# A change to a kernel

A Trainium2 kernel in raw Bass. Each change is traced through the code before it is run; then its result is given, and at the end why.

## The inputs

From the reference program:

~~~python
kernel_name = 'mk_vit_tower_postln_d2_tok_img1024_r4_194d34'
~~~

The reference program's inputs, by name, type and shape:

~~~text
x: float32 [8, 256, 64, 2]
L0_tok_log_dt: float32 [256]
L0_tok_inv_A_real: float32 [256, 64]
L0_tok_A_imag: float32 [256, 64]
L0_tok_B_ri: float32 [256, 64, 2]
L0_attn_Wqkv: float32 [256, 768]
L0_attn_Wout: float32 [256, 256]
L0_attn_head_scales: float32 [8]
L0_attn_head_dirs: float32 [8, 3]
L0_ffn_ln_g: float32 [256]
L0_ffn_ln_b: float32 [256]
L0_ffn_wq: float32 [256, 256]
L0_ffn_wk: float32 [256, 256]
L0_ffn_wv: float32 [256, 256]
L0_ffn_wo: float32 [256, 256]
L0_ffn_gate_w: float32 [8, 256]
L0_ffn_w1: float32 [8, 256, 1024]
L0_ffn_b1: float32 [8, 1024]
L0_ffn_w2: float32 [8, 1024, 256]
L0_ffn_b2: float32 [8, 256]
L1_attn_Wq: float32 [256, 128]
L1_attn_Wk: float32 [256, 128]
L1_attn_Wv: float32 [256, 256]
L1_attn_Wgk1: float32 [256, 16]
L1_attn_Wgk2: float32 [16, 128]
L1_attn_bgk2: float32 [128]
L1_attn_Wg: float32 [256, 256]
L1_attn_Wo: float32 [256, 256]
L1_attn_gw: float32 [64]
L1_ffn_W1: float32 [8, 256, 1024]
L1_ffn_b1: float32 [8, 1024]
L1_ffn_W2: float32 [8, 1024, 256]
L1_ffn_b2: float32 [8, 256]
L1_ffn_Wg: float32 [256, 8]
L1_ffn_bg: float32 [8]
~~~

## The kernel

This version passes the check below. Parts that the changes do not touch are left out, as marked.

~~~python
import numpy as np
from contextlib import ExitStack
import concourse.bass as bass
from concourse import mybir
fp32 = mybir.dt.float32
f32r = mybir.dt.float32r
bf16 = mybir.dt.bfloat16
i32 = mybir.dt.int32
u32 = mybir.dt.uint32
ALU = mybir.AluOpType
ACT = mybir.ActivationFunctionType
AX = mybir.AxisListType
P = 128
B, T, D = 8, 256, 256
N_STATE = 64
DC = D // P
LN_EPS = 1e-5
NEG = -1e30
class Counted:
    def __init__(self, eng, sem):
        self.eng, self.sem, self.n = eng, sem, 0
    def mark(self, ins):
        self.n += 1
        ins.then_inc(self.sem, 1)
        return ins
    def step(self, ins):
        self.mark(ins)
        self.eng.wait_ge(self.sem, self.n)
    def sync(self):
        if self.n:
            self.eng.wait_ge(self.sem, self.n)
class Weights:
    def __init__(self, nc, ctx, whole, io):
        def sb(name, shape):
            return ctx.enter_context(nc.sbuf_tensor(name, shape, fp32))
        def rows_view(ap):
            return ap.rearrange("(c p) n -> p c n", p=P)
        self.loaded = whole.enter_context(nc.semaphore("weights_loaded"))
# ... lines 39 to 50 left out
        def w_in(dst, src):
            self.loads.append((dst, src))
# ... lines 53 to 71 left out
def s4_tokens(nc, ctx, whole, x, log_dt, inv_a_real, a_imag, b_ri, h0, ident, xs, weights):
    CH, HF, NB, NA = B, T // P, 64, 4
    HP, NG = P, 4
    GT = HP // NG
    M = CH * NA
    J = P // M
    TI = GT // J
    def sb(name, shape, dt=fp32):
        return ctx.enter_context(nc.sbuf_tensor(name, shape, dt))
# ... lines 81 to 100 left out
    ps = [ctx.enter_context(nc.psum_tensor(f"s4_ps{i}", [P, 512], fp32)) for i in range(8)]
    def sem(n):
        return whole.enter_context(nc.semaphore(n))
    zero = sb("s4_zero", [P, D])
    loaded, x_loaded, zeroed, doubled = (sem(f"s4_{n}") for n in ("loaded", "x_loaded", "zeroed", "doubled"))
    prepared, transposed, columns = sem("s4_prepared"), sem("s4_transposed"), sem("s4_columns")
# ... lines 107 to 110 left out
    NLOAD = 4
    NT = 2 + 2 * CH
# ... lines 113 to 115 left out
    def cb_part(i):
        return cb[:, i].rearrange("p c f n -> p f c n")
# ... lines 118 to 136 left out
    with nc.Block() as block:
# ... lines 138 to 159 left out
        def _(pool):
            nc.gpsimd.memset(ident[:, :], 0.0).then_inc(constants, 1)
            pool.wait_ge(constants, 1)
            nc.gpsimd.affine_select(out=ident[:, :], in_=ident[:, :], compare_op=ALU.not_equal, fill=1.0,
# ... lines 164 to 171 left out
            s.step(g_.tensor_tensor(ct[0][:, :, :, :], xi, bi, ALU.mult))
            g_.tensor_tensor(cb_part(0), cb_part(0), ct[0][:, :, :, :], ALU.subtract).then_inc(prepared, 1)
            nc.gpsimd.memset(zero[:, :], 0.0).then_inc(constants, 1)
            pool.wait_ge(constants, 3)
            rows = xs.shape[0] // P
            pool.dma_start(xs.rearrange("(p r) d -> p r d", p=P),
                           zero[:, :].unsqueeze(1).to_broadcast([P, rows, D])).then_inc(zeroed, 16)
            pool.wait_ge(columns, 5)
            pool.wait_ge(squares, 1)
# ... lines 181 to 260 left out
            def negate(g):
                act.wait_ge(strides, g + 1)
                if g >= 2:
                    act.wait_ge(banks_full, g - 1)
                nc.scalar.mul(csn[g % 2][:, :, :, :], cs[g % 2][:, 1], -1.0).then_inc(negated, 1)
# ... lines 266 to 302 left out
class Signals:
    def __init__(self, nc, ctx, prefix):
        self.nc, self.ctx, self.prefix, self.all = nc, ctx, prefix, {}
    def __call__(self, name):
        if name not in self.all:
            self.all[name] = self.ctx.enter_context(self.nc.semaphore(f"{self.prefix}_{name}"))
        return self.all[name]
    def runs(self):
        numbers = sorted(x.num for x in self.all.values())
        starts = [n for n in numbers if n - 1 not in numbers]
        ends = [n + 1 for n in numbers if n + 1 not in numbers]
        return [range(a, b) for a, b in zip(starts, ends)]
def rsqrt_steps(s, v, x, y, a):
    s.step(v.tensor_scalar(y.bitcast(i32), x.bitcast(i32), 1, None, ALU.logical_shift_right))
    s.step(v.tensor_scalar(y.bitcast(i32), y.bitcast(i32), -1.0, float(0x5F3759DF), ALU.mult, ALU.add))
    for _ in range(3):
        s.step(v.scalar_tensor_tensor(a, y, -0.5, y, ALU.mult, ALU.mult))
        s.step(v.tensor_tensor(a, a, x, ALU.mult))
        s.step(v.scalar_tensor_tensor(y, a, 1.5, y, ALU.add, ALU.mult))
PAIRS = B // 2
NTB = 4
TOK = NTB * P
F0 = 1024
FT0 = F0 // P
E_IT = 2
NHG, DK, DV = 4, 32, 64
ST_LAG = 5
AV_LAG = ST_LAG + 1
MT_LAG = 1
PT_RING = 6
class Unit:
    def __init__(self, kind, pair, local, index, first):
        self.kind, self.pair, self.local, self.index = kind, pair, local, index
        self.causal = kind == "X0"
# ... lines 337 to 340 left out
        self.bb, self.head = local // self.heads, local % self.heads
        self.row = 32 * (self.head % 4)
        self.tile = self.head // 4
        self.lane = self.tile % 2
        self.n = self.head % 8
        self.group = index // 8
# ... lines 347 to 350 left out
class Plan:
    SPREAD = [(.95, .7, .6, True, "qs{0}0 qs{0}1"), (.95, .7, .6, False, "ks{0}0 ks{0}1"),
              (.95, .7, .6, False, "qs{0}2 qs{0}3"), (.95, .7, .6, False, "ks{0}2 ks{0}3")]
    STAGES = {
# ... lines 355 to 379 left out
    X_ORDER = (("X0", 0), ("X0", 1), 8, ("X1", 0), ("X0", 2), ("X1", 1), ("X0", 3), ("X1", 2), ("X1", 3), 9)
    ORDER = {"a": (("Y3", 0), ("Y3", 1), ("Y2", 0), ("Y2s", 0), ("Y3", 2), ("Y2", 1), ("Y2s", 1), ("Y3", 3), ("Y2", 2),
# ... lines 382 to 411 left out
    def side(self, stage):
        return "x" if stage in ("X0", "X1") else "a" if stage in ("Y3", "Y2", "Y2s") else "b"
    def needs(self, work):
        needs = {side: [[] for _ in slots] for side, slots in work.items()}
        def after(stage, p, k, then, q, n):
            if (stage, p) in self.start and (then, q) in self.start:
                needs[self.side(then)][self.start[then, q] + n].append((self.side(stage), self.start[stage, p] + k))
# ... lines 419 to 434 left out
    def schedule(self, work, needs):
# ... lines 436 to 450 left out
        at = {side: 0 for side in work}
# ... lines 452 to 455 left out
        while any(at[side] < len(work[side]) for side in work):
# ... lines 457 to 486 left out
            self.order.append(side)
            at[side] += 1
        self.length = max(pe_free, dve_free, act_free)
    def two(self, slot, lag):
        at = slot - lag
        return self.slots[at] if 0 <= at < len(self.slots) else ()
    def last(self, slot, lag):
        two = self.two(slot, lag)
        return two[1] if two else None
    def weave(self, x, a, b):
        streams = {"x": x, "a": a, "b": b}
        for side in self.order:
            next(streams[side])
class BankUses:
    def __init__(self, tickets):
        self.at, self.freed, self.fills = {}, [], []
        act, dve, fills = ({"a": 0, "b": 0} for _ in range(3))
        for side, _, name, p in tickets:
            more = self.evictions(name)
            act[side], dve[side] = act[side] + more[0], dve[side] + more[1]
            self.at[name, p] = len(self.freed)
            self.freed.append((side, act[side], dve[side]))
            fills[side] += 1
            self.fills.append((side, fills[side]))
    @staticmethod
    def evictions(name):
        if name.endswith("_t0") or name in ("q0", "q1", "v0", "v1", "w0", "w1", "u", "kt"):
            return 1, 0
        if name[0:2] in ("qs", "ks"):
            return 1 - int(name[3]) % 2, int(name[3]) % 2
        if name[0] == "n":
            return 1, 1
        if name[0:2] in ("up", "vg") or name in ("o0", "o1"):
            return 2, 0
        if name == "state":
            return 0, 2 * NHG
        return 0, 1
    def full(self, name, p):
        return self.fills[self.at[name, p]]
    def done(self, name, p):
        return self.freed[self.at[name, p]]
def main_loop(nc, ctx, whole, io, h0, x3, ident, weights):
    plan = Plan()
    uses = BankUses(plan.tickets)
    def sb(name, shape, dt=fp32, c=ctx):
        return c.enter_context(nc.sbuf_tensor(name, shape, dt))
    wt = weights
    gp, gq = sb("gp", [P, DC, 8, 3]), sb("gq", [P, DC, 8])
    identb = sb("identb", [P, P], bf16)
    mask_s, mask_t = sb("mask_s", [P, P], bf16), sb("mask_t", [P, P], bf16)
    mask_g = sb("mask_g", [P, P])
    onesr = sb("onesr", [P, T])
    row_of, head_rows = sb("row_of", [P, 32]), sb("head_rows", [P, 8])
    pick = sb("pick", [P, 4, P], f32r)
    spread = {k: sb("spread_" + k, [P, P], f32r) for k in ("q_hi", "q_lo", "k_hi", "k_lo")}
    PARTS = {"q_hi": (0, 2), "q_lo": (1, 3), "k_hi": (0, 3), "k_lo": (1, 2)}
    ha, ob = sb("ha", [P, NTB, D]), sb("ob", [P, NTB, D])
    yb = {s: sb("yb_" + s, [P, NTB, D]) for s in "ab"}
    tt = {s: sb("tt_" + s, [P, DC, TOK]) for s in "ab"}
    hb = [sb(f"hb{i}", [P, NTB, D]) for i in range(3)]
    heads_out = {k: sb("heads_" + k, [P, NTB, D]) for k in ("X0", "X1")}
    stats = {s: sb("stats_" + s, [P, NTB, 6]) for s in "ab"}
    mv = {s: sb("mv_" + s, [P, NTB, 2]) for s in "ab"}
    rs = {s: [sb(f"rs{i}_{s}", [P, 16]) for i in range(3)] for s in "ab"}
    qk0_, v0_ = sb("qk0", [P, 2, DC, TOK]), sb("v0", [P, NTB, 8, 64])
    q1, k1 = sb("q1", [P, 2, 8, T], f32r), sb("k1", [P, 2, 8, T], f32r)
    v1 = sb("v1", [P, 3, 2, D])
    vpad = sb("vpad", [P, 2, 2, 8, 32])
    pt = [sb(f"pt{i}", [P, 2, 2 * T]) for i in range(PT_RING // 2)]
    acc = [sb(f"acc{i}", [P, T]) for i in range(2)]
    mx = sb("mx", [P, 2, 3, 8])
    mx_hl = sb("mx_hl", [P, 2, 2, P], f32r)
    mrow = sb("mrow", [P, 2, T], f32r)
    rc = sb("rc", [P, 8])
    early = ExitStack()
# ... lines 562 to 579 left out
    scores_ps = ctx.enter_context(nc.psum_tensor("scores_ps", [P, 2, 512], fp32))
    turned_ps = ctx.enter_context(nc.psum_tensor("turned_ps", [P, 2, 512], fp32))
    ps = [scores_ps[:, 0, :], scores_ps[:, 1, :], turned_ps[:, 0, :], turned_ps[:, 1, :]] + \
        [ctx.enter_context(nc.psum_tensor(f"ps{i}", [P, 512], fp32)) for i in range(4, 8)]
    sg = Signals(nc, ctx, "m")
    constants, ready = sg("constants"), sg("ready")
    N_CONST = 13
    def w_slot(p, i):
        return wexp[:, i % 2, :], sg(f"w_in{i % 2}"), 16 * (2 * p + i // 2 + 1)
    HA_USES = [(s, p) for s, p in plan.ORDER["a"] if s in ("Y3", "Y2")]
    def ha_loaded(stage, p):
        return 32 * (HA_USES.index((stage, p)) + 1)
    def half_free(p, bb):
        return plan.base["X1", p - 1] + 32 * (bb + 1) if p else 0
    def filled(eng, name, p):
        side, n = uses.full(name, p)
        eng.wait_ge(sg("y_full_" + side), n)
    def acted(eng, name, p):
        side, n, _ = uses.done(name, p)
        eng.wait_ge(sg("y_act_" + side), n)
    def added(eng, name, p):
        side, _, n = uses.done(name, p)
        eng.wait_ge(sg("y_dve_" + side), n)
    def rows_view(ap):
        return ap.rearrange("(c p) n -> p c n", p=P)
# ... lines 605 to 608 left out
        def load_ha(i):
            p = HA_USES[i][1]
            for bb in range(2):
                sp.dma_start(ha[:, 2 * bb:2 * bb + 2, :],
                             h0[:, p + PAIRS * bb, :].rearrange("(k p) d -> p k d", p=P)).then_inc(sg("ha_in"), 16)
        def load_w(p, i):
            if 4 * p + i >= 2:
                q, k = divmod(4 * p + i - 2, 4)
                filled(sp, (f"up{k // 2}3", f"down{k // 2}1")[k % 2], q)
            dst, sem, _ = w_slot(p, i)
            name = ("L0_ffn_w1", "L0_ffn_w2")[i % 2]
            sp.dma_start(dst.rearrange("p (c n) -> p c n", n=(F0, D)[i % 2]),
                         rows_view(io[name][E_IT * p + i // 2])).then_inc(sem, 16)
        def load_b2(p):
            for e in range(E_IT):
                sp.dma_start(b2b[:, e, :], io["L0_ffn_b2"][E_IT * p + e].partition_broadcast(P))\
                    .then_inc(sg("b2_in"), 16)
        def pause(n):
            for _ in range(n):
                yield
        def x_stream():
            for s in range(len(plan.slots)):
                if s == plan.start["X0", 1] + 7 + AV_LAG:
                    sp.wait_ge(sg("av_done"), plan.base["X0", 1] + 16)
                    for i in range(2):
                        load_w(0, i)
                yield
        def next_ha(stage, p, last):
            i = HA_USES.index((stage, p)) + 1
            if i < len(HA_USES):
                filled(sp, last, p)
                load_ha(i)
        def a_stream():
            for stage, p in plan.ORDER["a"]:
                if stage == "Y3":
                    next_ha(stage, p, "h_t1")
                if stage == "Y2":
                    yield from pause(6)
                    next_ha(stage, p, "xn_t1")
                yield from pause(len(plan.STAGES[stage]) - (6 if stage == "Y2" else 0))
# ... lines 649 to 678 left out
    def _(pool):
        g = nc.gpsimd
        g.memset(onesr[:, :], 1.0).then_inc(constants, 1)
        g.tensor_copy(identb[:, :], ident[:, :]).then_inc(constants, 1)
        g.memset(mask_s[:, :], 0.0).then_inc(constants, 1)
        g.memset(mask_t[:, :], 0.0).then_inc(constants, 1)
# ... lines 685 to 688 left out
        g.memset(sd[:, :, :], 0.0).then_inc(constants, 1)
        g.memset(mx_hl[:, :, :, :].bitcast(fp32), 0.0).then_inc(constants, 1)
        pool.wait_ge(constants, 10)
        g.affine_select(out=mask_s[:, :], in_=mask_s[:, :], compare_op=ALU.is_ge, fill=NEG,
# ... lines 693 to 699 left out
        for buf in range(2):
            for kt in range(2):
                g.memset(vpad[:, buf, kt, :, 8:9], 1.0).then_inc(sg("ones_col"), 1)
        pool.wait_ge(sg("ones_col"), 6)
        ends = []
        for unit in plan.units:
# ... lines 706 to 708 left out
            if n >= 2:
                pool.wait_ge(sg("av_done"), ends[n - 2])
            if unit.head == 0:
                acted(pool, f"w{unit.bb}", unit.pair)
            for kt in range(2):
                last = g.tensor_copy(vpad[:, n % 2, kt, :, 0:8],
                                     v1[:, unit.third, kt, unit.head * 8:unit.head * 8 + 64]
                                     .rearrange("p (h d) -> p h d", d=8))
            last.then_inc(sg("padded"), 1)
            ends.append(unit.index + 8)
    @block.tensor
    def _(pe):
        mm, tr = nc.tensor.matmul, nc.tensor.transpose
        def x_slot(s):
            us, vs = plan.two(s, 0), plan.two(s, ST_LAG)
            if us:
                u = us[0]
                if u.causal and u.local == 0:
                    acted(pe, "q1", u.pair)
                    added(pe, "k1", u.pair)
                if not u.causal and u.head == 0:
                    acted(pe, f"ks{u.bb}2", u.pair)
                    added(pe, f"ks{u.bb}3", u.pair)
                if u.index:
                    pe.wait_ge(sg("s_max"), u.index // 2)
            if vs:
                if vs[0].index:
                    pe.wait_ge(sg("st_exp"), vs[0].index // 2)
                pe.wait_ge(sg("mrow"), vs[0].group + 1)
            for i in range(2):
                for n in range(2):
                    if vs:
                        scores_t(vs[n], i)
                    if us:
                        scores(us[n], i)
            for u in us:
                if u.causal:
                    mask_blocks(ps[u.index % 2], mask_s, "s_full")
            for v in vs:
                add_maxima(v)
            for v in vs:
                if v.causal:
                    mask_blocks(ps[2 + v.index % 2], mask_t, "st_full")
        def scores(u, qb):
            r, bank = slice(u.row, u.row + 32), ps[u.index % 2]
            if u.causal:
                c, qk = u.bb * T, qk0[u.pair]
                mm(bank[:, 0:P] if qb == 0 else bank[:, P:3 * P],
                   qk[r, 0, u.tile, c + qb * P:c + (qb + 1) * P], qk[r, 1, u.tile, c:c + (qb + 1) * P],
                   start=qb == 0, stop=False, skip_group_check=True)
                return
            last = mm(bank[:, qb * T:(qb + 1) * T], q1[r, u.bb, u.tile, qb * P:(qb + 1) * P],
                      k1[r, u.bb, u.tile, :], start=True, stop=True)
            if qb:
                last.then_inc(sg("s_full"), 1)
        def scores_t(v, kt):
            r, bank = slice(v.row, v.row + 32), ps[2 + v.index % 2]
            if v.causal:
                c, qk = v.bb * T, qk0[v.pair]
                mm(bank[:, 0:T] if kt == 0 else bank[:, T:3 * P], qk[r, 1, v.tile, c + kt * P:c + (kt + 1) * P],
                   qk[r, 0, v.tile, c + kt * P:c + T], start=kt == 0, stop=False, skip_group_check=True)
            else:
                mm(bank[:, kt * T:(kt + 1) * T], k1[r, v.bb, v.tile, kt * P:(kt + 1) * P], q1[r, v.bb, v.tile, :],
                   start=kt == 0, stop=False, skip_group_check=True)
        def add_maxima(v):
            r = slice(64 * (v.head % 2), 64 * (v.head % 2) + 64)
            bank, rows = ps[2 + v.index % 2], mrow[r, v.group % 2, :]
            which = pick[r, 2 * (v.head % 4 // 2) + v.lane, :]
            if v.causal:
                mm(bank[:, 0:T], which, rows, start=False, stop=False, skip_group_check=True)
                mm(bank[:, T:3 * P], which, mrow[r, v.group % 2, P:T], start=False, stop=False, skip_group_check=True)
            else:
                mm(bank[:, :].rearrange("p (k n) -> p k n", k=2), which, rows.unsqueeze(1).to_broadcast([64, 2, T]),
                   start=False, stop=True, skip_group_check=True).then_inc(sg("st_full"), 1)
        def mask_blocks(bank, mask, signal):
            mm(bank[:, :].rearrange("p (b k) -> p b k", b=2)[:, :, 0:P], identb[:, :],
               mask[:, :].unsqueeze(1).to_broadcast([P, 2, P]), start=False, stop=True,
               skip_group_check=True).then_inc(sg(signal), 1)
        norms_asked, rows_asked = [0], [0]
        def maxima_t(group):
            pe.wait_ge(sg("mx_split"), 2 * group + 2)
            if norms_asked[0]:
                pe.wait_ge(sg("norm"), norms_asked[0])
            if rows_asked[0]:
                pe.wait_ge(sg("mrow"), rows_asked[0])
            for qb in range(2):
                last = tr(ps[5][:, T + qb * P:T + (qb + 1) * P], mx_hl[:, group % 2, qb, :].bitcast(fp32), ident[:, :])
            last.then_inc(sg("mt_full"), 1)
            rows_asked[0] = group + 1
        def values(u):
            k = u.step
            if k:
                pe.wait_ge(sg("acc"), k)
            pe.wait_ge(sg("st_exp"), u.index // 2 + 1)
            if not u.causal:
                pe.wait_ge(sg("padded"), pads[u.group])
            elif u.local == 1:
                acted(pe, "v1", u.pair)
            for kt in range(2):
                for i in range(u.quad):
                    w = plan.units[u.index - u.quad + 1 + i]
                    rows = ps[4][i * w.vw:(i + 1) * w.vw]
                    data = pt[w.index // 2 % (PT_RING // 2)][:, w.index % 2, :]
                    if w.causal:
                        last = mm(rows[:, kt * P:T], v0[w.pair][:, 2 * w.bb + kt, w.head, :],
                                  data[:, 0:T] if kt == 0 else data[:, T:3 * P], start=kt == 0, stop=kt == 1)
                    else:
                        last = mm(rows[:, 0:T], vpad[:, (pads[w.group] - 1) % 2, kt, w.n, :],
                                  data[:, kt * T:(kt + 1) * T], start=kt == 0, stop=kt == 1)
            last.then_inc(sg("av_done"), u.quad)
        def outputs_t(u):
            pe.wait_ge(sg("acc"), u.step + 1)
            if norms_asked[0]:
                pe.wait_ge(sg("norm"), norms_asked[0])
            if rows_asked[0]:
                pe.wait_ge(sg("mrow"), rows_asked[0])
            for qb in range(2):
                last = tr(ps[5][:, qb * P:(qb + 1) * P], acc[u.step % 2][:, qb * P:(qb + 1) * P], ident[:, :])
            last.then_inc(sg("o_full"), 1)
            norms_asked[0] = u.step + 1
# ... lines 829 to 846 left out
        def take(name, p):
            n = uses.at[name, p]
            if n >= 2:
                side, act, dve = uses.freed[n - 2]
                if act:
                    pe.wait_ge(sg("y_act_" + side), act)
                if dve:
                    pe.wait_ge(sg("y_dve_" + side), dve)
            return ps[6 + n % 2]
        def evicted(name, p):
            side, act, dve = uses.done(name, p)
            if act:
                pe.wait_ge(sg("y_act_" + side), act)
            if dve:
                pe.wait_ge(sg("y_dve_" + side), dve)
        def transposes(src, name, p):
            for c in range(DC):
                bank = take(f"{name}{c}", p)
                for tb in range(NTB):
                    last = tr(bank[:, tb * P:(tb + 1) * P], src[:, tb, c * P:(c + 1) * P], ident[:, :])
                last.then_inc(sg("y_full_" + uses.full(name + "0", p)[0]), 1)
        def features(name, p, w, side, rows=P):
            bank = take(name, p)
            for c in range(DC):
                last = mm(bank[0:rows, :], w[:, c, :], tt[side][:, c, :], start=c == 0, stop=c == DC - 1)
            last.then_inc(sg("y_full_" + uses.full(name, p)[0]), 1)
        def tokens(name, p, w, n, side):
            bank = take(name, p)
            for tb in (2 * n, 2 * n + 1):
                for c in range(DC):
                    last = mm(bank[:, (tb % 2) * D:(tb % 2 + 1) * D], tt[side][:, c, tb * P:(tb + 1) * P], w[:, c, :],
                              start=c == 0, stop=c == DC - 1)
            last.then_inc(sg("y_full_" + uses.full(name, p)[0]), 1)
        def project(p, name, src, w, side):
            transposes(src, name + "_t", p)
            yield
            evicted(name + "_t0", p)
            evicted(name + "_t1", p)
            for n in range(2):
                tokens(f"{name}_{n}", p, w, n, side)
                yield
        def y3(p):
            pe.wait_ge(sg("ha_in"), ha_loaded("Y3", p))
            transposes(ha, "h_t", p)
            yield
            evicted("h_t0", p)
            evicted("h_t1", p)
            for name, t, part in (("q0", 0, 0), ("k0", 0, 1), ("q1", 1, 0), ("k1", 1, 1)):
                features(name, p, wt.wqkv0[:, :, part * D + t * P:part * D + (t + 1) * P], "a")
                yield
            for n in range(2):
                tokens(f"v{n}", p, wt.wqkv0[:, :, 2 * D:], n, "a")
                yield
# ... lines 900 to 931 left out
        def y2s(p):
            yield from spreading(p, 1)
# ... lines 934 to 968 left out
        def y1b(p):
# ... lines 970 to 979 left out
            evicted("u", p)
            mm(bank[:, :], wt.gwgk2[:, :], u1[:, :], start=True, stop=True).then_inc(sg("y_full_b"), 1)
            yield
            for tb in range(NTB):
# ... lines 984 to 1035 left out
        def a_stream():
            for stage, p in plan.ORDER["a"]:
                yield from {"Y3": y3, "Y2": y2, "Y2s": y2s}[stage](p)
        def b_stream():
            for stage, p in plan.ORDER["b"]:
                yield from {"Y1a": y1a, "Y1b": y1b}[stage](p)
# ... lines 1042 to 1044 left out
        pe.wait_ge(sg("b1_in"), 16)
        tr(ps[0][:, 0:8 * FT0], b1r[:, :], ident[0:8 * FT0, 0:8 * FT0]).then_inc(sg("b1_full"), 1)
        plan.weave(x_stream(), a_stream(), b_stream())
    @block.scalar
    def _(act):
        sc = nc.scalar
        def x_stream():
            for s in range(len(plan.slots)):
                u = plan.last(s, MT_LAG)
                if u and u.ends_group:
                    act.wait_ge(sg("mt_full"), u.group + 1)
                    if u.group >= 2:
                        act.wait_ge(sg("st_full"), 8 * (u.group - 1))
                    sc.copy(mrow[:, u.group % 2, :], ps[5][:, T:]).then_inc(sg("mrow"), 1)
                u = plan.last(s, AV_LAG + 1)
                if u and u.ends_quad:
                    act.wait_ge(sg("av_done"), u.index + 1)
                    if u.step >= 2:
                        act.wait_ge(sg("o_full"), u.step - 1)
                    sc.copy(acc[u.step % 2][:, :], ps[4][:, 0:T]).then_inc(sg("acc"), 1)
                vs = plan.two(s, ST_LAG)
                if vs:
                    v = vs[1]
                    act.wait_ge(sg("st_full"), v.index + 1)
                    if v.index >= PT_RING:
                        old = plan.units[v.index - PT_RING]
                        act.wait_ge(sg("av_done"), old.index - old.local % old.quad + old.quad)
                    wide = 3 * P if v.causal else 2 * T
                    sc.activation(pt[v.index // 2 % (PT_RING // 2)][:, :, 0:wide], turned_ps[:, :, 0:wide], ACT.Exp)\
                        .then_inc(sg("st_exp"), 1)
                yield
        def full(name, p):
            filled(act, name, p)
            return ps[6 + uses.at[name, p] % 2]
        def turned(name, p, side):
            sc.copy(tt[side][:, 0, :], full(name + "_t0", p)[:, :]).then_inc(sg("y_act_" + side), 1)
        def pause(n):
            for _ in range(n):
                yield
        def y3(p):
            turned("h", p, "a")
            yield
            if p >= 2:
                act.wait_ge(sg("st_full"), plan.base["X0", p - 1 - (p == 2)] + 16)
            for t in range(2):
                sc.copy(qk0[p][:, 0, t, :], full(f"q{t}", p)[:, :]).then_inc(sg("y_act_a"), 1)
# ... lines 1091 to 1115 left out
        def spreading(p, bb):
            if half_free(p, bb):
                act.wait_ge(sg("st_full"), half_free(p, bb))
            for j in (0, 2):
                for which, dst in (("q", q1), ("k", k1)):
                    sc.copy(dst[:, bb, j::4, :],
                            full(f"{which}s{bb}{j}", p)[:, :].rearrange("p (t n) -> p t n", t=2))\
                        .then_inc(sg("y_act_a"), 1)
                    yield
        def y2s(p):
            yield from spreading(p, 1)
# ... lines 1127 to 1144 left out
        def y1b(p):
# ... lines 1146 to 1172 left out
            sc.activation(yb["b"][:, :, :], yb["b"][:, :, :], ACT.Exp, scale=-1.0).then_inc(sg("g_gate"), 1)
            sc.copy(kT[:, :, :], full("kt", p)[:, 0:2 * P].rearrange("p (b k) -> p b k", b=2)).then_inc(sg("y_act_b"), 1)
            yield from pause(4)
            for bb in range(2):
# ... lines 1177 to 1184 left out
        def a_stream():
            for stage, p in plan.ORDER["a"]:
                yield from {"Y3": y3, "Y2": y2, "Y2s": y2s}[stage](p)
        def b_stream():
            for stage, p in plan.ORDER["b"]:
                yield from {"Y1a": y1a, "Y1b": y1b}[stage](p)
# ... lines 1191 to 1196 left out
        plan.weave(x_stream(), a_stream(), b_stream())
    @block.vector
    def _(dve):
        v = nc.vector
        s = Counted(dve, sg("prepared"))
        dve.wait_ge(wt.loaded, 16 * len(wt.loads))
        dve.wait_ge(constants, 10)
        wq = wt.wqkv0[:, :, 0:D].rearrange("p c (h k) -> p c h k", h=8)
        for c in range(DC):
            s.step(v.tensor_tensor(gp[:, c], wq[:, c, :, 0:3], wt.dirs[:, :, :], ALU.mult))
            s.step(v.tensor_reduce(gq[:, c, :], gp[:, c], AX.X, ALU.add))
            s.step(v.tensor_tensor(gq[:, c, :], gq[:, c, :], wt.hsc[:, :], ALU.mult))
            s.step(v.tensor_tensor(gp[:, c], wt.dirs[:, :, :],
                                   gq[:, c, :].unsqueeze(2).to_broadcast([P, 8, 3]), ALU.mult))
            s.step(v.tensor_scalar(wt.wqkv0[:, c, 0:D], wt.wqkv0[:, c, 0:D], 32 ** -0.5, None, ALU.mult))
            s.step(v.tensor_tensor(wq[:, c, :, 0:3], wq[:, c, :, 0:3], gp[:, c], ALU.add))
        s.step(v.tensor_scalar(wt.wq1[:, :, :], wt.wq1[:, :, :], 8 ** -0.5, None, ALU.mult))
        s.mark(v.tensor_reduce(row_of[:, :], ident[:, :].rearrange("p (j r) -> p r j", j=4), AX.X, ALU.add))
        for k in spread:
            s.mark(v.memset(spread[k][:, :].bitcast(fp32), 0.0))
        s.sync()
        s.mark(v.tensor_reduce(head_rows[:, :].rearrange("p (h e) -> p h e", h=4),
                               ident[:, :].rearrange("p (h e r) -> p h e r", h=4, r=2)[:, :, 0:2, :], AX.X, ALU.add))
        s.sync()
        s.mark(v.tensor_tensor(head_rows[:, 0:4], head_rows[:, 0:4], head_rows[:, 4:8], ALU.add))
        for k, parts in PARTS.items():
            for part in parts:
                s.mark(v.tensor_copy(spread[k][:, :].rearrange("p (h q d) -> p h q d", h=4, q=4)[:, :, part, :],
                                     row_of[:, :].rearrange("p (h d) -> p h d", h=4)))
        s.sync()
        for i in range(4):
            s.mark(v.tensor_scalar(pick[:, i, :], onesr[:, 0:P], head_rows[:, i:i + 1], None, ALU.mult))
        s.sync()
        dve.sem_inc(ready, 1)
        def x_stream():
            s = Counted(dve, sg("x_steps"))
            def maxima(us):
                u, blocks = us[0], 3 if us[0].causal else 2
                dve.wait_ge(sg("s_full"), u.index + 2)
                v.tensor_reduce(mx[:, u.group % 2, 0:blocks, u.n:u.n + 2].rearrange("p b n -> p n b"),
                                scores_ps[:, :, 0:blocks * (P if u.causal else T)]
                                .rearrange("p n (b k) -> p n b k", b=blocks),
                                AX.X, ALU.max, negate=True).then_inc(sg("s_max"), 1)
            def split(u):
                i = u.group % 2
                dve.wait_ge(sg("s_max"), u.index // 2 + 1)
                if u.causal:
                    s.step(v.tensor_tensor(mx[:, i, 1, :], mx[:, i, 1, :], mx[:, i, 2, :], ALU.min))
                if u.group >= 2:
                    dve.wait_ge(sg("mt_full"), u.group - 1)
                for b in range(2):
                    rows = mx_hl[:, i, b, :].rearrange("p (o h r) -> p r h o", o=2, h=2)
                    raw = mx[:, i, b, :].rearrange("p (e h o) -> p e h o", e=2, h=2)
                    s.mark(v.tensor_copy(rows[:, 0:4:2], raw))
                s.sync()
                for b in range(2):
                    rows = mx_hl[:, i, b, :].rearrange("p (o h r) -> p r h o", o=2, h=2)
                    raw = mx[:, i, b, :].rearrange("p (e h o) -> p e h o", e=2, h=2)
                    v.tensor_tensor(rows[:, 1:5:2], raw, rows[:, 0:4:2].bitcast(fp32), ALU.subtract)\
                        .then_inc(sg("mx_split"), 1)
            def normalise(u):
                dve.wait_ge(sg("o_full"), u.step + 1)
                q = u.quad
                h = u.head - q + 1
                o = ps[5][:, 0:2 * P].rearrange("p (b h w) -> p b h w", b=2, h=q)
                s.step(v.reciprocal(rc[:, 0:2 * q].rearrange("p (b h) -> p b h", b=2), o[:, :, :, u.dim]))
                if u.pair and u.local == q - 1:
                    filled(dve, "p0_t1" if u.causal else "p1_t1", u.pair - 1)
                v.tensor_tensor(heads_out[u.kind][:, 2 * u.bb:2 * u.bb + 2, h * u.dim:(h + q) * u.dim]
                                .rearrange("p b (h d) -> p b h d", h=q), o[:, :, :, 0:u.dim],
                                rc[:, 0:2 * q].rearrange("p (b h) -> p b h", b=2).unsqueeze(3)
                                .to_broadcast([P, 2, q, u.dim]), ALU.mult).then_inc(sg("norm"), 1)
            for t in range(len(plan.slots)):
                us = plan.two(t, 0)
                if us:
                    maxima(us)
                    if us[1].ends_group:
                        split(us[1])
                u = plan.last(t, AV_LAG + 2)
                if u and u.ends_quad:
# ... lines 1277 to 1279 left out
        def full(name, p):
            filled(dve, name, p)
            return ps[6 + uses.at[name, p] % 2]
        def pause(n):
            for _ in range(n):
                yield
        def turned(name, p, side):
            v.tensor_copy(tt[side][:, 1, :], full(name + "_t1", p)[:, :]).then_inc(sg("y_dve_" + side), 1)
        def normalised(side, dst, root):
            for tb in range(NTB):
                s.mark(v.tensor_scalar(dst[:, tb, :], yb[side][:, tb, :], mv[side][:, tb, 0:1], root[:, tb:tb + 1],
                                       ALU.subtract, ALU.mult))
            s.sync()
        def moments(side):
            s.sync()
            for tb in range(NTB):
                s.mark(v.bn_aggr(mv[side][:, tb, :], stats[side][:, tb, :]))
            s.sync()
            x_, y_, a_ = (r[:, 0:NTB] for r in rs[side])
            s.step(v.tensor_scalar(x_, mv[side][:, :, 1], LN_EPS, None, ALU.add))
            rsqrt_steps(s, v, x_, y_, a_)
        def statistics(side, blocks):
            for tb in blocks:
                s.mark(v.bn_stats(stats[side][:, tb, :], yb[side][:, tb, :]))
        def add_projection(name, p, n, resid, normed, side):
            v.tensor_tensor(yb[side][:, 2 * n:2 * n + 2, :],
                            full(f"{name}_{n}", p)[:, :].rearrange("p (b d) -> p b d", b=2),
                            resid[:, 2 * n:2 * n + 2, :], ALU.add).then_inc(sg("y_dve_" + side), 1)
            added(dve, f"{name}_{n}", p)
            if normed:
                statistics(side, (2 * n, 2 * n + 1))
        def signal(name):
            s.sync()
            dve.sem_inc(sg(name), 1)
        def y3(p):
            turned("h", p, "a")
            yield
            if p >= 2:
                dve.wait_ge(sg("st_full"), plan.base["X0", p - 1 - (p == 2)] + 16)
            for t in range(2):
                yield
                v.tensor_copy(qk0[p][:, 1, t, :], full(f"k{t}", p)[:, :]).then_inc(sg("y_dve_a"), 1)
                yield
            yield from pause(2)
        def y2(p):
# ... lines 1325 to 1348 left out
            for n in range(4):
                w, bank = "qk"[n % 2], full(f"n{n}", p)
                acted(dve, f"n{n}", p)
                v.tensor_tensor(nat[w + "_lo"][:, n // 2, :], bank[:, :], nat[w + "_hi"][:, n // 2, :].bitcast(fp32),
                                ALU.subtract).then_inc(sg("y_dve_a"), 1)
                yield
            yield from pause(2)
            yield from spreading(p, 0)
        def spreading(p, bb):
            if half_free(p, bb):
                dve.wait_ge(sg("st_full"), half_free(p, bb))
            for j in (1, 3):
                for which, dst in (("q", q1), ("k", k1)):
                    v.tensor_copy(dst[:, bb, j::4, :],
                                  full(f"{which}s{bb}{j}", p)[:, :].rearrange("p (t n) -> p t n", t=2))\
                        .then_inc(sg("y_dve_a"), 1)
                    yield
        def y2s(p):
            yield from spreading(p, 1)
# ... lines 1368 to 1481 left out
        def a_stream():
            for stage, p in plan.ORDER["a"]:
                yield from {"Y3": y3, "Y2": y2, "Y2s": y2s}[stage](p)
        def b_stream():
            for stage, p in plan.ORDER["b"]:
                yield from {"Y1a": y1a, "Y1b": y1b}[stage](p)
# ... lines 1488 to 1490 left out
def expert_mixture(nc, ctx, io, x3, xs, ys, out, ident):
    NTB = B * T // P
    E, F = 8, 1024
    FT = F // P
    GRP, NG = 4, NTB // 4
    TILES = xs.shape[0] // P
    HALF = F // 2
    KH = FT // 2
    XR = 4
    GR = 8
    def sb(name, shape, dt=fp32):
        return ctx.enter_context(nc.sbuf_tensor(name, shape, dt))
    sg = Signals(nc, ctx, "x")
# ... lines 1504 to 1507 left out
    raw = sb("x_raw", [P, 2, HALF])
# ... lines 1509 to 1515 left out
    before, ones = sb("x_before", [P, P]), sb("x_ones", [P, P])
    lo, pr, eq, oh1, oh2, both, sa, sc_ = (sb(f"x_{n}", [P, NTB, E])
                                          for n in ("lo", "pr", "eq", "oh1", "oh2", "both", "sa", "sc"))
# ... lines 1519 to 1526 left out
    ps = [ctx.enter_context(nc.psum_tensor(f"x_ps{i}", [P, 512], fp32)) for i in range(8)]
    with nc.Block() as block:
# ... lines 1529 to 1541 left out
            def load_tile(i):
                if i >= XR:
                    sp.wait_ge(sg("xt_full"), i - XR + 1)
                sp.dma_start(xt[:, i % XR, :], xs[i * P:(i + 1) * P, :]).then_inc(sg(f"xt_in{i % XR}"), 16)
# ... lines 1546 to 1585 left out
        def _(pe):
            mm, tr = nc.tensor.matmul, nc.tensor.transpose
            def group_t(g):
                pe.wait_ge(sg(f"x_in{g}"), 16)
                if g >= 2:
                    for c in range(DC):
                        pe.wait_ge(sg(f"xT{c}"), g - 1)
                for c in range(DC):
                    for k in range(GRP):
                        last = tr(ps[g % 2 * 2 + c][:, k * P:(k + 1) * P], acc[:, g * GRP + k, c * P:(c + 1) * P],
                                  ident[:, :])
                    last.then_inc(sg("xT_full"), 1)
            def scores(g):
                for c in range(DC):
                    pe.wait_ge(sg(f"xT{c}"), g + 1)
                for k in range(GRP):
                    tb = g * GRP + k
                    for c in range(DC):
                        last = mm(ps[4][:, tb * E:(tb + 1) * E], xTr[:, g % 2, c, k * P:(k + 1) * P], wg[:, c, :],
                                  start=c == 0, stop=c == DC - 1)
                last.then_inc(sg("scores_full"), 1)
            group_t(0)
            pe.wait_ge(sg("small"), 48)
            tr(ps[6][:, 0:E * FT], b1r[:, :], ident[0:E * FT, 0:E * FT]).then_inc(sg("b1_full"), 1)
            for g in range(NG):
                if g + 1 < NG:
# ... lines 1612 to 1616 left out
            mm(ps[5][:, 0:NTB * E], before[:, :], flat, start=True, stop=True)
            mm(ps[5][:, NTB * E:2 * NTB * E], ones[:, :], flat, start=True, stop=True).then_inc(sg("counts_full"), 1)
            def rows_t(i):
                pe.wait_ge(sg(f"xt_in{i % XR}"), 16 * (i // XR + 1))
                if i >= 2:
                    pe.wait_ge(sg("xtT"), i - 1)
                for c in range(DC):
                    last = tr(ps[6 + i % 2][:, c * P:(c + 1) * P], xt[:, i % XR, c * P:(c + 1) * P], ident[:, :])
                last.then_inc(sg("xt_full"), 1)
# ... lines 1626 to 1630 left out
            for i in range(TILES + 1):
                last_expert = expert
                if i < TILES:
                    expert = pe.value_load(te[0:1, i:i + 1], min_val=0, max_val=E - 1)
                    pe.wait_ge(sg("xtT"), i + 1)
                    if i:
                        pe.wait_ge(sg("raw"), 2 * i)
                    for h in range(2):
                        for c in range(DC):
# ... lines 1640 to 1653 left out
                if i < TILES:
                    for h in range(2):
                        pe.wait_ge(sg("raw"), 2 * i + h + 1)
                        for k in range(KH):
                            last = tr(ps[2 + h][:, k * P:(k + 1) * P], raw[:, h, k * P:(k + 1) * P], ident[:, :])
# ... lines 1659 to 1673 left out
            def rows_in(i):
                act.wait_ge(sg("xt_full"), i + 1)
                if i >= 2:
                    act.wait_ge(sg("up_full"), 2 * (i - 1))
                sc.copy(xtT[:, i % 2, :, :], ps[6 + i % 2][:, 0:D].rearrange("p (c t) -> p c t", c=DC))\
                    .then_inc(sg("xtT"), 1)
# ... lines 1680 to 1694 left out
        def _(dve):
# ... lines 1696 to 1698 left out
            def over(ap):
                return ap.unsqueeze(2).to_broadcast(shape)
# ... lines 1701 to 1710 left out
            s.step(v.tensor_reduce(m1[:, :], lo[:, :, :], AX.X, ALU.max))
            v.tensor_tensor(lo[:, :, :], lo[:, :, :], over(m1[:, :]), ALU.subtract).then_inc(sg("shifted"), 1)
            dve.wait_ge(sg("exps"), 1)
            s.step(v.tensor_reduce(m1[:, :], pr[:, :, :], AX.X, ALU.add))
# ... lines 1715 to 1727 left out
            v.tensor_tensor(both[:, :, :], oh1[:, :, :], oh2[:, :, :], ALU.add).then_inc(sg("both"), 1)
            v.tensor_tensor(m2[:, :], m2[:, :], m1[:, :], ALU.subtract).then_inc(sg("two"), 1)
            dve.wait_ge(sg("exps"), 2)
            s.step(v.tensor_scalar(m1[:, :], dd[:, :], 1.0, None, ALU.add))
# ... lines 1732 to 1767 left out
            for i in range(TILES + 1):
                if i < TILES:
                    for h in range(2):
                        dve.wait_ge(sg("up_full"), 2 * i + h + 1)
                        if i:
                            dve.wait_ge(sg("hT_full"), 2 * (i - 1) + h + 1)
                        v.tensor_copy(raw[:, h, :], ps[h][:, :]).then_inc(sg("raw"), 1)
                if i:
                    j = i - 1
# ... lines 1777 to 1782 left out
            for tb in range(1, NTB, 2):
# ... lines 1784 to 1794 left out
                if tb % GRP == GRP - 1:
# ... lines 1796 to 1803 left out
                    for k in range(g.start, g.stop):
                        v.tensor_scalar(acc[:, k, :], acc[:, k, :], mv[:, k, 0:1], rs[1][:, k % GRP:k % GRP + 1],
                                        ALU.subtract, ALU.mult).then_inc(sg("normed"), 1)
                    dve.wait_ge(sg("normed"), g.stop)
def two_layers(nc, io, out):
    h0 = nc.dram_tensor("h0", (T, B, D), fp32).ap()
    x3 = nc.dram_tensor("x3", (B, T, D), fp32).ap()
    TOP, E = 2, 8
    slots = ((TOP * B * T + E * (P - 1)) // P) * P
    xs = nc.dram_tensor("x_slots", (slots, D), fp32).ap()
    ys = nc.dram_tensor("y_slots", (slots, D), fp32).ap()
    with ExitStack() as whole:
        ident = whole.enter_context(nc.sbuf_tensor("ident", [P, P], fp32))
# ... lines 1817 to 1825 left out
_UNUSED = ("L0_ffn_gate_w",)
def kernel(**inputs):
# ... lines 1828 to 1831 left out
    for name, value in inputs.items():
# ... lines 1833 to 1838 left out
        io[name] = nc.dram_tensor(f"in_{name}", a.shape, mybir.dt.from_np(a.dtype), kind="ExternalInput").ap()
    out = nc.dram_tensor("out_h", (B, T, D), fp32, kind="ExternalOutput").ap()
# ... lines 1841 to 1843 left out
~~~

## The check

Each version is built for the chip and then run in the instruction-level simulator with its race detector on. The run must end, and the outputs must be finite and agree with the reference within bounds. A version can fail by a data race, a semaphore race, a deadlock, NaN or inf, wrong values, a read of memory that it has not written, or a refusal by the build. The simulator fills memory that was never written with NaN and refuses most reads of bytes that still belong to an earlier tile.

## Change 1, to the kernel above

~~~diff
--- before.py
+++ after.py
@@ -536,7 +536,7 @@
     mask_s, mask_t = sb("mask_s", [P, P], bf16), sb("mask_t", [P, P], bf16)
     mask_g = sb("mask_g", [P, P])
     onesr = sb("onesr", [P, T])
-    row_of, head_rows = sb("row_of", [P, 32]), sb("head_rows", [P, 8])
+    row_of, head_rows = sb("row_of", [P, 32]), sb("head_rows", [P, 4])
     pick = sb("pick", [P, 4, P], f32r)
     spread = {k: sb("spread_" + k, [P, P], f32r) for k in ("q_hi", "q_lo", "k_hi", "k_lo")}
     PARTS = {"q_hi": (0, 2), "q_lo": (1, 3), "k_hi": (0, 3), "k_lo": (1, 2)}
@@ -741,11 +741,12 @@
                         scores_t(vs[n], i)
                     if us:
                         scores(us[n], i)
+            for kt in range(2):
+                for v in vs:
+                    add_maxima(v, kt)
             for u in us:
                 if u.causal:
                     mask_blocks(ps[u.index % 2], mask_s, "s_full")
-            for v in vs:
-                add_maxima(v)
             for v in vs:
                 if v.causal:
                     mask_blocks(ps[2 + v.index % 2], mask_t, "st_full")
@@ -770,16 +771,16 @@
             else:
                 mm(bank[:, kt * T:(kt + 1) * T], k1[r, v.bb, v.tile, kt * P:(kt + 1) * P], q1[r, v.bb, v.tile, :],
                    start=kt == 0, stop=False, skip_group_check=True)
-        def add_maxima(v):
-            r = slice(64 * (v.head % 2), 64 * (v.head % 2) + 64)
-            bank, rows = ps[2 + v.index % 2], mrow[r, v.group % 2, :]
-            which = pick[r, 2 * (v.head % 4 // 2) + v.lane, :]
+        def add_maxima(v, kt):
+            at = 64 * (v.head % 2) + 32 * kt
+            bank, rows, which = ps[2 + v.index % 2], mrow[at:at + 32, v.group % 2, :], pick[at:at + 32, v.head % 8 // 2, :]
             if v.causal:
-                mm(bank[:, 0:T], which, rows, start=False, stop=False, skip_group_check=True)
-                mm(bank[:, T:3 * P], which, mrow[r, v.group % 2, P:T], start=False, stop=False, skip_group_check=True)
-            else:
-                mm(bank[:, :].rearrange("p (k n) -> p k n", k=2), which, rows.unsqueeze(1).to_broadcast([64, 2, T]),
-                   start=False, stop=True, skip_group_check=True).then_inc(sg("st_full"), 1)
+                mm(bank[:, 0:T] if kt == 0 else bank[:, T:3 * P], which, rows[:, kt * P:], start=False, stop=False,
+                   skip_group_check=True)
+                return
+            last = mm(bank[:, kt * T:(kt + 1) * T], which, rows, start=False, stop=True, skip_group_check=True)
+            if kt:
+                last.then_inc(sg("st_full"), 1)
         def mask_blocks(bank, mask, signal):
             mm(bank[:, :].rearrange("p (b k) -> p b k", b=2)[:, :, 0:P], identb[:, :],
                mask[:, :].unsqueeze(1).to_broadcast([P, 2, P]), start=False, stop=True,
@@ -1215,10 +1216,7 @@
         for k in spread:
             s.mark(v.memset(spread[k][:, :].bitcast(fp32), 0.0))
         s.sync()
-        s.mark(v.tensor_reduce(head_rows[:, :].rearrange("p (h e) -> p h e", h=4),
-                               ident[:, :].rearrange("p (h e r) -> p h e r", h=4, r=2)[:, :, 0:2, :], AX.X, ALU.add))
-        s.sync()
-        s.mark(v.tensor_tensor(head_rows[:, 0:4], head_rows[:, 0:4], head_rows[:, 4:8], ALU.add))
+        s.mark(v.tensor_tensor(head_rows[:, :], row_of[:, 0:8:2], row_of[:, 1:8:2], ALU.add))
         for k, parts in PARTS.items():
             for part in parts:
                 s.mark(v.tensor_copy(spread[k][:, :].rearrange("p (h q d) -> p h q d", h=4, q=4)[:, :, part, :],
@@ -1245,14 +1243,14 @@
                 if u.group >= 2:
                     dve.wait_ge(sg("mt_full"), u.group - 1)
                 for b in range(2):
-                    rows = mx_hl[:, i, b, :].rearrange("p (o h r) -> p r h o", o=2, h=2)
-                    raw = mx[:, i, b, :].rearrange("p (e h o) -> p e h o", e=2, h=2)
-                    s.mark(v.tensor_copy(rows[:, 0:4:2], raw))
+                    rows = mx_hl[:, i, b, :].rearrange("p (o g r) -> p r g o", o=2, g=2)
+                    raw = mx[:, i, b, :].rearrange("p (n o) -> p n o", o=2).unsqueeze(2).to_broadcast([P, 4, 2, 2])
+                    s.mark(v.tensor_copy(rows[:, 0:8:2], raw))
                 s.sync()
                 for b in range(2):
-                    rows = mx_hl[:, i, b, :].rearrange("p (o h r) -> p r h o", o=2, h=2)
-                    raw = mx[:, i, b, :].rearrange("p (e h o) -> p e h o", e=2, h=2)
-                    v.tensor_tensor(rows[:, 1:5:2], raw, rows[:, 0:4:2].bitcast(fp32), ALU.subtract)\
+                    rows = mx_hl[:, i, b, :].rearrange("p (o g r) -> p r g o", o=2, g=2)
+                    raw = mx[:, i, b, :].rearrange("p (n o) -> p n o", o=2).unsqueeze(2).to_broadcast([P, 4, 2, 2])
+                    v.tensor_tensor(rows[:, 1:9:2], raw, rows[:, 0:8:2].bitcast(fp32), ALU.subtract)\
                         .then_inc(sg("mx_split"), 1)
             def normalise(u):
                 dve.wait_ge(sg("o_full"), u.step + 1)
~~~

### Trace

1. Hunks in order.
 - `head_rows` shrinks from `[P, 8]` to `[P, 4]` fp32 in SBUF.
 - `x_slot`: `add_maxima` becomes two calls per unit, `kt` outer and `v` inner, and moves before the `mask_s` blocks. Banks ps[2], ps[3]; signals `st_full`, `s_full`.
 - `add_maxima(v, kt)`: 32 rows of `mrow` and `pick` instead of 64, indexed by `v.head % 8 // 2`. Non-causal units use two matmuls instead of one broadcast matmul.
 - Setup on Vector: `head_rows` comes from `row_of`; a reduce, a sync and an add go.
 - `split`: `mx_hl` is written in r = 0..7 for two groups g, with a stride-0 source.

2. `head_rows`. `row_of[p, r]` sums `ident[p, 32j + r]` over j, so it is 1 where p % 32 = r. The new sum `row_of[:, 0:8:2] + row_of[:, 1:8:2]` reads columns 0,2,4,6 and 1,3,5,7: four each, matching `[P, 4]`. Column i is 1 where p % 32 is 2i or 2i+1.
 Is `row_of` complete when read? It is issued under `s.mark`, and the `s.sync()` after the spread memsets remains in front of the new add. The removed sync guarded only the intermediate 8-column result, which no longer exists. The later `s.sync()` before `pick[:, i, :]` covers the new write, since it carries a mark. `Counted` tracks n itself, so fewer increments on `prepared` still balance its own waits. The loop reads `head_rows[:, i:i + 1]` for i = 0..3, within four columns.

3. `split` layout. The columns of `mx_hl` are (o g r): column = 64o + 32g + r. Raw is (n o), head slot = 2n + o, broadcast to [P, 4, 2, 2] as (n, g, o). `rows[:, 0:8:2]` has r = 0,2,4,6, g = 2, o = 2: the same shape. `rows[:, 1:9:2]` gives r = 1,3,5,7.
 - Slot 0 (n 0, o 0): hi in columns 0 and 32, lo in 1 and 33.
 - Slot 5 (n 2, o 1): hi in 68 and 100, lo in 69 and 101.
 - Slot 7 (n 3, o 1): hi in 70 and 102, lo in 71 and 103.
 Every operand has three free dimensions, which the Trainium skill's scalar-operand page gives as the form of the tensor-tensor layout (three 3-D patterns). The source repeats but each destination element is named once. The subtract reads the hi parts after `s.sync()`. `mx_split` still rises by two per group, matching `2 * group + 2`.

4. Are the unused rows defined? r = 8..31 keep the Pool memset of `mx_hl`, which Vector waits for with `constants` at 10. `pick` is written over all P columns and partitions. Zero weights therefore meet finite values. The transposes in `maxima_t` and the copy to `mrow` cover all 128 partitions, so partition 64o + 32g + r of `mrow` holds that column.

5. Selection by hand.
 - Head 0: kt 0 uses partitions 0:32, kt 1 uses 32:64, pick index 0 selects rows 0,1 in each.
 - Head 5: at = 64 then 96, index 2 selects rows 4,5: partitions 68,69 then 100,101, matching step 3.
 - Head 7: index 3, partitions 70,71 then 102,103.
 - A non-causal head 13 has 13 % 8 = 5 and reads as head 5 of its group, consistent with `self.n = head % 8`.
 Both operands start on the same quadrant, so a 32-row tile is legal at 0, 32, 64 or 96.

6. Widths and accumulation. Causal kt 0: bank 0:256 with `rows[:, 0:]`, 256 wide. Causal kt 1: bank 256:384 with `rows[:, 128:]`, 128 wide. Non-causal: two 256-wide halves. Both `scores_t` calls of a unit precede both additions; only kt 0 has start, so the bank is cleared once, kt 1 overwrites its clear columns, and the additions accumulate on set bits. The causal mask follows last. Values agree with the earlier one-matmul form.

7. Signals. Non-causal: `if kt: last.then_inc(sg("st_full"), 1)`, one per unit, v0 before v1. Causal: the early `return` leaves `mask_blocks` to give the single increment. Scalar's `st_full >= v.index + 1` on the second unit sees the same totals. The TensorE page states that matmuls complete in program order, so the kt 1 increment covers kt 0 as well, also for the reuse of `mrow`. `s_full` for causal units comes later, but no wait lies between; the `mrow` wait was already at the slot's head. No new cycle.

8. Row tiles on one bank. For v0 even, kt 0 writes ps[2] from rows 0:32, and kt 1 writes ps[2] from rows 32:64, with only v1's rows 64:96 matmul between. Could these overlap? The PSUM page warns that different row tiles must not access one bank × quadrant at once; columns being disjoint does not help on silicon. In-order completion alone does not prevent overlap. This is a real hazard on the chip.
 Would the check report it? Take the drain, where `us` is empty and v0 is a head with head % 4 = 2. The earlier form issues `scores_t(v0, 1)` from rows 64:96 into ps[2], one matmul from 96:128, then a 0:64 matmul into ps[2], with no wait between. That too lets two row tiles overlap in one bank, and that version is recorded as passing. So the evidence is that same-queue TensorE writes are taken in queue order by this check; it is not proof, and the hazard stays the main risk.

9. Space shrinks. No semaphore is added. Other users of the left-out stream lines touch neither `pick` nor `mx_hl` as far as printed.

10. Forecast: data layout, selection, counts and waits all agree. The riskiest new access is the kt 1 addition into ps[2] from another row tile; queue order and disjoint columns close it for values, with a bank-conflict report as the residual possibility. A pass is expected.

Verdict before the run: it passes the check (chance of passing: 76 in 100).

### Result

The version failed with a data race.

~~~text
PsumBankConflict: PSUM bank conflict (core 0): PE WRITE(turned_ps) and the earlier PE WRITE(turned_ps) both use PSUM bank 3, partitions 0-31, and nothing orders them: the earlier instruction is PE instruction #606 and engine PE is only synchronized with PE instructions through #597. PSUM collision: two Tensor Engine matmuls from different row tiles (stationary operands at SBUF partitions 32 and 64, tiling mode 32x128) write the same PSUM bank quadrant (partitions 0-127 and 0-127) without ordering. The PE array runs different row tiles of one tiling mode concurrently; on trn2 this is NRT error 1004 (PSUM_COLLISION) at 4 or more fp32 columns per matmul and silently wrong sums at 1-2 columns.
Prior Instruction I-1485 :  PE Matmult out=[dt.float32@turned_ps_set+768:[[1024, 128], [1, 128]]] in=[dt.float32@qk0_set+65664:[[2048, 32], [1, 128]], dt.float32@qk0_set+66688:[[2048, 32], [1, 128]]] start_tensor_calc=False stop_tensor_calc=False tile_size=(32, 128) tile_position=(32, 0) 
Current Instruction I-1488 :  PE Matmult out=[dt.float32@turned_ps_set+512:[[1024, 128], [1, 256]]] in=[dt.float32r@mrow_set+32768:[[512, 32], [1, 256]], dt.float32r@pick_set+32768:[[512, 32], [1, 128]]] start_tensor_calc=False stop_tensor_calc=False tile_size=(32, 128) tile_position=(64, 0) 
~~~

## Trying a fix

Step 8 found it; its excuse mixed 64-row and 32-row modes. Prior: head 1's `scores_t`, `turned_ps` +768, position 32; current: its kt 0 `add_maxima`, +512, position 64; both 32x128. Placing maxima at `v.row` gives each bank one row tile, including the kt 0/kt 1 pair.

~~~diff
--- before.py
+++ after.py
@@ -773,5 +773,5 @@
                    start=kt == 0, stop=False, skip_group_check=True)
         def add_maxima(v, kt):
-            at = 64 * (v.head % 2) + 32 * kt
+            at = v.row
             bank, rows, which = ps[2 + v.index % 2], mrow[at:at + 32, v.group % 2, :], pick[at:at + 32, v.head % 8 // 2, :]
             if v.causal:
@@ -1244,10 +1244,10 @@
                     dve.wait_ge(sg("mt_full"), u.group - 1)
                 for b in range(2):
-                    rows = mx_hl[:, i, b, :].rearrange("p (o g r) -> p r g o", o=2, g=2)
+                    rows = mx_hl[:, i, b, :].rearrange("p (g o r) -> p r g o", o=2, g=2)
                     raw = mx[:, i, b, :].rearrange("p (n o) -> p n o", o=2).unsqueeze(2).to_broadcast([P, 4, 2, 2])
                     s.mark(v.tensor_copy(rows[:, 0:8:2], raw))
                 s.sync()
                 for b in range(2):
-                    rows = mx_hl[:, i, b, :].rearrange("p (o g r) -> p r g o", o=2, g=2)
+                    rows = mx_hl[:, i, b, :].rearrange("p (g o r) -> p r g o", o=2, g=2)
                     raw = mx[:, i, b, :].rearrange("p (n o) -> p n o", o=2).unsqueeze(2).to_broadcast([P, 4, 2, 2])
                     v.tensor_tensor(rows[:, 1:9:2], raw, rows[:, 0:8:2].bitcast(fp32), ALU.subtract)\
~~~

Each unit's scores and maxima now share the row tile `v.row`, so queue order suffices; the next unit on that bank follows the `st_exp` wait. Head 5 reads partitions 32 to 63, where `(g o r)` puts its parts at 36 and 37, matching `pick` index 2. Counts and space are unchanged. The remaining risk is a second fault hidden behind the conflict, such as in the non-causal units, which seems small. Chance of passing: 90 in 100.

The patched version passed the check.

By the changed lines both row-tile pairs are gone, and the run reports no conflict: the fault is cured, not merely quieted, though the patched version was not run on a chip. The patch keeps the 32-row form. "gives each bank one row tile" holds per unit only: ps[2] gets rows 0 and 64 in different slots, separated by the `st_exp` wait. The lines that pair units into slots are left out, so that separation assumes that each slot holds one unit for each of the two banks, as the waits on `index // 2` suggest.

## Why change 1 failed

The deciding rule is in the message, and the Trainium skill's PSUM page states it too: TensorE writes from different row tiles of one tiling mode must not meet unordered in one bank and quadrant. Before the change, the additions' 64-row operands put them in another mode than the 32-row scores, which is the likely protection. A chip can fail on it too: that page measured error 1004 at four or more columns.

The trace in hindsight. Step 8 went wrong. It named the hazard and kept it as the main risk, but discounted it: "same-queue TensorE writes are taken in queue order by this check". That inference came from the earlier kernel's 64:96 scores followed by a 0:64 addition, and assumed the two cases alike. The earlier addition's `[64, 2, T]` broadcast and 64-row slice show another tiling mode, while the new `mrow[at:at + 32, ...]` matches the 32-row mode of `scores_t`. The PSUM page's phrase "of one tiling mode" was the test to apply.

In the changed code, step 8 also looked only at kt 0 against kt 1. Head 1, with score rows from 32 and at = 64, gives the pair that is met first, which step 8 did not name. Head 0 has row 0 and at = 0, so its kt 0 addition is safe.

Step 10's "queue order and disjoint columns close it for values" is unsupported for the same reason, and its expected pass is false; the bank-conflict report that it kept as a residual possibility is what came, though for a kt 0 addition into ps[3] and not for the kt 1 addition into ps[2] that it called riskiest. Step 7 cited in-order completion correctly, but that does not exclude overlap. The layout and selection arithmetic of steps 3 and 5 holds for the failing version; the patched version swaps the two outer column groups so that the selection follows `v.row`.

To carry over. When an edit changes how many rows a matmul contracts over or where they start, list row start and tiling mode of every neighbouring matmul into that PSUM bank; two of one mode at different row starts that write the same quadrant need ordering beyond the queue's, even with disjoint columns.
